# A change to a kernel

A Trainium2 kernel in raw Bass. Each change is traced through the code before it is run; then its result is given, and at the end why.

## The inputs

The reference program's inputs, by name, type and shape:

~~~text
x: float32 [6250, 256]
src: int32 [200000]
dst: int32 [200000]
edge_weight: float32 [200000]
L0_gnn_weight: float32 [256, 256]
L0_gnn_bias: float32 [256]
L0_mix_Wq: float32 [256, 256]
L0_mix_bq: float32 [256]
L0_mix_Wk: float32 [256, 256]
L0_mix_bk: float32 [256]
L0_mix_Wv: float32 [256, 256]
L0_mix_bv: float32 [256]
L0_mix_Wo: float32 [256, 256]
L0_mix_bo: float32 [256]
L0_mix_W1: float32 [256, 1024]
L0_mix_b1: float32 [1024]
L0_mix_W2: float32 [1024, 256]
L0_mix_b2: float32 [256]
L0_mix_ln1_g: float32 [256]
L0_mix_ln1_b: float32 [256]
L0_mix_ln2_g: float32 [256]
L0_mix_ln2_b: float32 [256]
L0_ffn_gamma: float32 [256]
L0_ffn_beta: float32 [256]
L0_ffn_Wr: float32 [256, 8]
L0_ffn_br: float32 [8]
L0_ffn_W1: float32 [8, 256, 512]
L0_ffn_b1: float32 [8, 512]
L0_ffn_W2: float32 [8, 512, 256]
L0_ffn_b2: float32 [8, 256]
~~~

## The kernel

This version passes the check below. Parts that the changes do not touch are left out, as marked.

~~~python
import concourse.bass as bass
from concourse import mybir
from contextlib import ExitStack
F32 = mybir.dt.float32
BF16 = mybir.dt.bfloat16
F16 = mybir.dt.float16
F32R = mybir.dt.float32r
I32 = mybir.dt.int32
I16 = mybir.dt.int16
U32 = mybir.dt.uint32
ALU = mybir.AluOpType
ACT = mybir.ActivationFunctionType
AX = mybir.AxisListType.X
ds = bass.ds
P = 128
N = 6250
NE = 200000
D = 256
KC = D // P
NH = 8
DH = D // NH
FF = 1024
FC = FF // P
E = 8
H = 512
HC = H // P
EPS = 1e-5
NB = -(-N // P)
LASTN = N - (NB - 1) * P
GB = 4
FULL = NB // GB
# ... lines 32 to 85 left out
def local(g, s):
    return s - (BEGIN + g * EVERY)
TOPK = 2
PT = 2 * P
CAP = NB * P + PT
# ... lines 91 to 103 left out
def wait(eng, sem, value, passed=None):
# ... lines 105 to 108 left out
class Chain:
    def __init__(self, eng, sem, passed=None):
        self.eng, self.sem, self.base, self.off, self.k, self.passed = eng, sem, 0, 0, 0, passed
    def __call__(self, ins, apart=False):
        self.k += 1
        ins.then_inc(self.sem, 1)
        (wait_apart if apart else wait)(self.eng, self.sem, self.off + (self.base + self.k), self.passed)
# ... lines 116 to 146 left out
WHOLE = float(1 << 23)
def program(nc, x, src, dst, edge_weight, gnn_w, gnn_b, Wq, bq, Wk, bk, Wv, bv, Wo, bo,
# ... lines 149 to 155 stand in the diff
    with ctx:
        def sem(name):
            return ctx.enter_context(nc.semaphore(name))
        def alloc(stack, name, shape, dt=F32):
            return stack.enter_context(nc.sbuf_tensor(name, shape, dt))
# ... lines 161 to 164 left out
        b1_cols = alloc(ctx, "b1_cols", [P, E, HC])
        ps = [ctx.enter_context(nc.psum_tensor(f"ps{i}", [P, 512], F32)) for i in range(8)]
        early = ExitStack()
        wg_sb = alloc(early, "wg_sb", [P, KC, D])
        wkv_sb = alloc(early, "wkv_sb", [P, KC, 2 * D])
        wq_sb = alloc(early, "wq_sb", [P, KC, D])
        wo_sb = alloc(early, "wo_sb", [P, KC, D])
        w1_sb = alloc(early, "w1_sb", [P, KC, FF])
        w2_sb = alloc(early, "w2_sb", [P, FC, D])
        bkv_b = alloc(early, "bkv_b", [P, 2 * D])
        row_b = alloc(early, "row_b", [P, 7, D])
# ... lines 176 to 183 stand in the diff
        stats = alloc(early, "stats", [P, GB, 6])
        gmv = alloc(early, "gmv", [P, GB, 2])
        grs = alloc(early, "grs", [P, GB])
        fmv = alloc(early, "fmv", [P, GB, 2])
        frs = alloc(early, "frs", [P, GB])
# ... lines 189 to 198 left out
        before = alloc(sorting, "before", [P, JT, JT, CH], BF16)
        fresh = alloc(sorting, "fresh", [P, CH, NB + 1])
        k16 = alloc(sorting, "k16", [P, 2])
        zeros = alloc(sorting, "zeros", [P, 800], BF16)
# ... lines 203 to 236 left out
        xn1 = alloc(sorting, "xn1", [P, GB, D])
        xnT1 = alloc(sorting, "xnT1", [P, KC, GB * P])
# ... lines 239 to 250 left out
        rows = [alloc(early, f"rows{h}", [P, HALF, D]) for h in range(ROWS)]
        hot = [alloc(early, f"hot{h}", [P, HALF, P]) for h in range(HOTS)]
# ... lines 253 to 264 stand in the diff
        tmp = qneg[:, :, :].rearrange("p c n -> p (c n)").rearrange("p (t d) -> p t d", d=D)
        fin = alloc(early, "fin", [P, GB, D])
        h1 = alloc(early, "h1", [P, GB, D])
        hT = xnT
        uT = alloc(early, "uT", [P, FC, GB * P])
# ... lines 270 to 273 left out
        R = alloc(early, "R", [P, NB + 1, D])
# ... lines 275 to 296 left out
        either = alloc(late, "either", [P, GB, E])
# ... lines 298 to 326 left out
        xb = [work[:, 3 + k, :].rearrange("p (t d) -> p t d", d=D) for k in range(2)]
# ... lines 328 to 330 left out
        mixw_in = sem("mixw_in")
# ... lines 332 to 342 left out
        z_ready = sem("z_ready")
# ... lines 344 to 355 left out
        xn_done = sem("xn_done")
        tr_done = sem("tr_done")
        trc_done = sem("trc_done")
        kv_done = sem("kv_done")
# ... lines 360 to 373 left out
        kvbd_done = sem("kvbd_done")
        iota_done = sem("iota_done")
# ... lines 376 to 398 stand in the diff
        qphi_done = sem("qphi_done")
        att_done = sem("att_done")
        attn_done = sem("attn_done")
        wo_done = sem("wo_done")
        var1_done = sem("var1_done")
# ... lines 404 to 408 left out
        relu_done = sem("relu_done")
# ... lines 410 to 449 left out
        xb_in = [sem(f"xb_in{k}") for k in range(2)]
# ... lines 451 to 454 left out
        MIXW_DMAS = 18
        LATE_DMAS = 4
        SCAT_ALL = NQ * CH // STREAMS * 16
        STORES = 16 * (FULL + 1)
        EARLY = (3, 4, 6, 7)
        LATER = (5, 0, 1, 2)
        def flagged(q, k, kept):
            if kept:
                return flags[:, ds(q, 1), :].rearrange("p a (j b c) -> p (a j) b c", b=NB, c=CH)
# ... lines 464 to 466 left out
        def blocks(g):
            return GB if g < FULL else 1
        def stores_before(g, k):
            return 16 * len(range(k, g + 1, 3))
        def sends_before(g, k):
            return sum(16 * TOPK * blocks(n) for n in range(k, g + 1, ZB))
# ... lines 473 to 476 left out
        def _(sp):
# ... lines 478 to 483 left out
            def load_x(to, g, nb, done):
                if nb == GB:
                    sp.dma_start(to[:, :, :], x[ds(g * (GB * P), GB * P), :].rearrange("(t p) d -> p t d", p=P)).then_inc(done, 16)
                else:
                    sp.dma_start(to[0:LASTN, 0, :], x[FULL * GB * P:N, :]).then_inc(done, 16)
            load_x(xin, 0, GB, x_in)
            for w, a in ((wg_sb[:, :, :], gnn_w), (wkv_sb[:, :, 0:D], Wk), (wkv_sb[:, :, D:2 * D], Wv),
                         (wq_sb[:, :, :], Wq), (wo_sb[:, :, :], Wo), (w1_sb[:, :, :], W1), (w2_sb[:, :, :], W2)):
                sp.dma_start(w, a.rearrange("(c p) n -> p c n", p=P)).then_inc(mixw_in, 16)
            for n, a in enumerate((bo, b2, ln1_g, ln1_b, ln2_g, ln2_b, gnn_b)):
                sp.dma_start(row_b[:, n, :], a.partition_broadcast(P)).then_inc(mixw_in, 16)
            sp.dma_start(bkv_b[:, 0:D], bk.partition_broadcast(P)).then_inc(mixw_in, 16)
            sp.dma_start(bkv_b[:, D:2 * D], bv.partition_broadcast(P)).then_inc(mixw_in, 16)
# ... lines 497 to 512 stand in the diff
            table = slots[0:NSLOT, :].rearrange("(g p) c -> p g c", p=P)
            def load_slots(w):
                n = min(WT, NG - w * WT)
                if w >= 2:
                    sp.wait_ge(conv_done, w)
                lo = FIRST if w == 0 else 0
# ... lines 519 to 544 stand in the diff
                sp.dma_start(br_b[:, :], br.partition_broadcast(P)).then_inc(late_in, 16)
                sp.dma_start(router_f[:, :, :], Wr.rearrange("(c p) n -> p c n", p=P)).then_inc(late_in, 16)
                for e in EARLY:
                    load_expert(e)
            def store_resid(g):
                row = g * (GB * P)
                sp.wait_ge(mix_done, g + 1)
                sp.dma_start(resid[row:row + blocks(g) * P, :].rearrange("(t p) d -> p t d", p=P),
                             fin[:, 0:blocks(g), :]).then_inc(resid_stored, 16)
# ... lines 554 to 575 stand in the diff
                if s == LOADED + 1:
                    first_tail_loads()
            store_resid(FULL)
            def store_v(g):
                row = g * (GB * P)
                sp.wait_ge(v_done, g + 1)
                if g < FULL:
                    sp.dma_start(out[row:row + GB * P, :].rearrange("(t p) d -> p t d", p=P),
                                 y[g % 3][:, :, :]).then_inc(v_stored[g % 3], 16)
                else:
# ... lines 586 to 592 stand in the diff
                    sp.wait_ge(v_stored[g % 3], stores_before(g - 3, g % 3))
                    load_rows(y[g % 3], resid, g, y_in[g % 3])
            store_v(0)
            load_xb(2)
            sp.wait_ge(resid_stored, STORES)
# ... lines 598 to 605 left out
            def load_pair(i):
# ... lines 607 to 615 left out
                row = sp.value_load(row_i[0:1, i:i + 1], min_val=0, max_val=E * CAP)
                sp.dma_start(zt[i % RING][:, :, :], routed[ds(row, PT), :].rearrange("(t p) c -> p t c", p=P)).then_inc(zt_in[i % RING], 16)
# ... lines 618 to 633 left out
        def _(pool):
            seq = Chain(pool, pool_seq)
            pool.memset(zeros[:, :], 0.0).then_inc(z_ready, 1)
# ... lines 637 to 641 left out
            pool.iota(blank[:, :, :].rearrange("p t c -> p (t c)").bitcast(I16).rearrange("p (t c) -> p t c", c=RECW)[:, :, RECW - 1],
                      [[1, ZW0 // RECW]], base=0, channel_multiplier=0).then_inc(z_ready, 1)
# ... lines 644 to 689 left out
            pool.wait_ge(sup_stored, STORES)
# ... lines 691 to 760 left out
        def _(pe):
            pe.wait_ge(consts, 1)
            pe.wait_ge(z_ready, 1)
# ... lines 764 to 784 left out
            pe.matmul(counts, lhsT=zeros[:, 0:P], rhs=zeros[:, 0:NB * CH], start=False, stop=True).then_inc(tot_done, 1)
# ... lines 786 to 788 left out
            def transposes(nb, source, banks, done):
                for c in range(KC):
                    for j in range(nb):
                        last = pe.transpose(ps[banks[c]][:, j * P:(j + 1) * P], source[:, j, c * P:(c + 1) * P], ident[:, :])
                last.then_inc(done, 1)
# ... lines 794 to 834 left out
            def products(i, j):
                if j == 0:
                    pe.wait_ge(trc_done, i + 1)
                if j >= 2 or not (isinstance(i, int) and i == 0):
                    pe.wait_ge(sup_read, i * GB + (j - 1))
                for c in range(KC):
                    last = pe.matmul(ps[5 + j % 2][:, 0:D], lhsT=xnT1[:, c, j * P:(j + 1) * P], rhs=wg_sb[:, c, :],
                                     start=(c == 0), stop=(c == KC - 1))
                last.then_inc(sup_done, 1)
            def turn(i, nb):
                pe.wait_ge(xn_done, i + 1)
                if not (isinstance(i, int) and i == 0):
                    pe.wait_ge(trc_done, i)
                transposes(nb, xn1, (4, 7), tr_done)
# ... lines 849 to 863 left out
            pe.wait_ge(mixw_in, 16 * MIXW_DMAS)
# ... lines 865 to 874 left out
            def sum_half(s):
                h, o = s % ROWS, s % HOTS
                pe.wait_ge(hot_done, s + 1)
                for q in range(UNITS):
# ... lines 879 to 881 left out
                    for t in range(2):
# ... lines 883 to 901 stand in the diff
                n = P if b < NB - 1 else LASTN
# ... lines 903 to 905 left out
                                     rhs=vaug[0:n, b % 2, c, 0:P + 1], start=False, stop=False, skip_group_check=True)
# ... lines 907 to 916 stand in the diff
                T = nb * P
# ... lines 918 to 922 left out
                for hh in range(KC):
                    pe.matmul(ps[6 + hh][:, 0:T], lhsT=kvbd[:, hh, :], rhs=qphi[:, hh, 0:T], start=True, stop=True)
                    last = pe.matmul(ps[4 + hh][:, 0:T], lhsT=ksel[:, hh, :], rhs=qphi[:, hh, 0:T], start=True, stop=True)
# ... lines 926 to 933 left out
            def hidden(n, nb, chunks):
                T = nb * P
                if 0 in chunks:
                    pe.wait_ge(trhc_done, n + 1)
                for f in chunks:
                    if f >= 2:
                        pe.wait_ge(relu_done, n * FC + (f - 1))
                    for c in range(KC):
                        last = pe.matmul(ps[4 + f % 2][:, 0:T], lhsT=w1_sb[:, c, f * P:(f + 1) * P], rhs=hT[:, c, 0:T],
                                         start=(c == 0), stop=(c == KC - 1))
                    last.then_inc(ff1_done, 1)
            def contracted(n, j, nb):
                if j == 0:
                    pe.wait_ge(relu_done, n * FC + FC)
                for f in range(FC):
                    last = pe.matmul(ps[6 + j // 2][:, (j % 2) * D:(j % 2 + 1) * D], lhsT=uT[:, f, j * P:(j + 1) * P],
                                     rhs=w2_sb[:, f, :], start=(f == 0), stop=(f == FC - 1))
# ... lines 951 to 963 stand in the diff
                    accumulate(NB - 1)
                    pe.matmul(ps[7][:, 0:2 * (P + 4)], lhsT=ones[:, :], rhs=nought[:, 0:2 * (P + 4)],
                              start=False, stop=True).then_inc(kvacc_done, 1)
                for g in range(FULL + 1):
                    l, nb = local(g, s), blocks(g)
# ... lines 969 to 972 left out
                            contracted(g, j, nb)
# ... lines 974 to 986 stand in the diff
                        attention(g, nb, g)
# ... lines 988 to 1005 left out
            def ranked(g, nb):
                pe.wait_ge(mask_done, g + 1)
                row = either[:, 0:nb, :].rearrange("p t e -> p (t e)")
                pe.matmul(ps[7][:, 0:nb * E], lhsT=tri_l[:, :], rhs=row, start=True, stop=True)
                pe.matmul(ps[7][:, GB * E:(GB + nb) * E], lhsT=ones[:, :], rhs=row, start=True, stop=True).then_inc(rank_done, 1)
# ... lines 1011 to 1076 left out
        def _(act):
            act.wait_ge(z_ready, 2)
# ... lines 1079 to 1092 left out
            def copy_transposed(n, nb, banks, wait, to, done):
                T = nb * P
                act.wait_ge(wait, n + 1)
                for c in range(KC):
                    last = act.activation(to[:, c, 0:T], ps[banks[c]][:, 0:T], ACT.Copy)
                last.then_inc(done, 1)
# ... lines 1099 to 1107 left out
            def count(q):
                if not (isinstance(q, int) and q == 0):
                    act.wait_ge(t1v_done, q)
                act.activation(nrun[:, :, 1:NB + 1], tally[:, ds(q * CH, CH), :], ACT.Copy,
# ... lines 1112 to 1114 left out
            def take(i, j, nb):
# ... lines 1116 to 1119 left out
                if j == nb - 1:
                    act.wait_ge(sup_read, i * GB + nb)
                    act.dma_start(support[ds(i * (GB * P), nb * P), :].rearrange("(t p) d -> p t d", p=P),
                                  sup_sb[:, 0:nb, :]).then_inc(sup_stored, 16)
            def deviate(i, nb):
                act.wait_ge(var_done, i + 1)
                act.activation(frs[:, 0:nb], fmv[:, 0:nb, 1], ACT.Sqrt, bias=eps_col[:, 0:1]).then_inc(std_done, 1)
            def normalise(i, nb):
# ... lines 1128 to 1133 stand in the diff
            def pair(i, nb, nxt, kept):
                if not (isinstance(i, int) and i == 0):
# ... lines 1136 to 1144 left out
                if nxt:
                    normalise(i + 1, nxt)
# ... lines 1147 to 1152 stand in the diff
            deviate(0, GB)
            normalise(0, GB)
            copy_transposed(0, GB, (4, 7), tr_done, xnT1, trc_done)
# ... lines 1156 to 1168 left out
            def keys(b):
                if b >= 2:
                    act.wait_ge(acc_done, b - 1)
                act.wait_ge(kraw_done, b + 1)
# ... lines 1173 to 1179 stand in the diff
                if s + AHEAD_HOT < STEPS_G:
# ... lines 1181 to 1188 stand in the diff
                        for f in range((l - 9) * 4, (l - 8) * 4):
# ... lines 1190 to 1197 stand in the diff
                            act.activation(qneg[:, hh, 0:nb * P], qneg[:, hh, 0:nb * P], ACT.Exp).then_inc(qexp_done, 1)
                    if l == 6:
                        act.wait_ge(var1_done, g + 1)
                        act.activation(grs[:, 0:nb], gmv[:, 0:nb, 1], ACT.Sqrt, bias=eps_col[:, 0:1]).then_inc(std1_done, 1)
                    if l == 8:
                        copy_transposed(g, nb, (6, 7), trh_done, hT, trhc_done)
                    if l == 14:
                        act.wait_ge(var2_done, g + 1)
                        act.activation(frs[:, 0:nb], fmv[:, 0:nb, 1], ACT.Sqrt, bias=eps_col[:, 0:1]).then_inc(std2_done, 1)
            def turned(g):
                T = blocks(g) * P
                act.wait_ge(zt_done, g + 1)
                for c in range(KC):
                    last = act.activation(zT[:, c, 0:T], ps[4 + c][:, 0:T], ACT.Copy)
                last.then_inc(ztc_done, 1)
            def deviation(g):
                nb = blocks(g)
                act.wait_ge(var_t, g + 1)
                act.activation(lrs[:, g % 2, 0:nb], lrs[:, g % 2, 0:nb], ACT.Sqrt).then_inc(std_t, 1)
            def odds(g):
                nb = blocks(g)
# ... lines 1219 to 1248 left out
            def take_up(i):
# ... lines 1250 to 1255 left out
                act.activation(w1_sel[q][:, :], w_all[:, ds(e, 1), 0, :].rearrange("p e n -> p (e n)"), ACT.Copy).then_inc(w1_done, 1)
# ... lines 1257 to 1276 left out
        def _(dve):
# ... lines 1278 to 1300 left out
            def flag(q, k, n, kept=False):
                if not kept:
                    dve.wait_ge(oh_read, n - 1)
                dve.tensor_tensor(out=flagged(q, k, kept),
                                  in0=bkt[:, ds(q * BATCH, BATCH)].rearrange("p (j c) -> p j c", c=CH)[:, :, None, :].to_broadcast([P, JT, NB, CH]),
                                  in1=iota_b[:, None, :, :].to_broadcast([P, JT, NB, CH]), op=ALU.is_equal).then_inc(oh_done, 1)
# ... lines 1307 to 1317 left out
            dve.tensor_tensor(out=gspan[:, 1, :], in0=gspan[:, 0, :], in1=gcount[:, :], op=ALU.subtract).then_inc(gspan_done, 1)
# ... lines 1319 to 1332 left out
            def locate(q):
# ... lines 1334 to 1342 left out
                seq(dve.scalar_tensor_tensor(out=reach[:, :, :], in0=first[:, :, :], scalar=k16[:, 0:1], in1=shift[:, :, :],
                                             op0=ALU.is_le, op1=ALU.mult))
# ... lines 1345 to 1351 left out
            def position(q, k, kept):
                b3 = bkt[:, ds(q * BATCH, BATCH)].rearrange("p (j c) -> p j c", c=CH)
                dve.tensor_tensor(out=same[:, :, :, :], in0=b3[:, :, None, :].to_broadcast([P, JT, JT, CH]),
                                  in1=b3[:, None, :, :].to_broadcast([P, JT, JT, CH]), op=ALU.is_equal)
                dve.wait_ge(oh_read, q + (NQ + 1))
                dve.scalar_tensor_tensor(out=rank[:, :, :], in0=first[:, :, 0:NB].rearrange("p c b -> p b c"), scalar=float(RUN),
                                         in1=ps[1][:, 0:NB * CH].rearrange("p (b c) -> p b c", c=CH),
                                         op0=ALU.mult, op1=ALU.add).then_inc(t1v_done, 1)
                dve.wait_ge(t1v_done, q + 1)
                seq(dve.tensor_tensor(out=marks[:, :, 0:NB, :], in0=flagged(q, k, kept),
                                      in1=rank[:, None, :, :].to_broadcast([P, JT, NB, CH]), op=ALU.mult))
                seq(dve.tensor_tensor(out=marks[:, :, NB:MROWS, :], in0=same[:, :, :, :], in1=before[:, :, :, :], op=ALU.mult))
# ... lines 1364 to 1369 left out
                dve.tensor_tensor(out=high_b[:, :], in0=pos_i[:, :], in1=low_i[:, :], op=ALU.subtract)
                seq(dve.tensor_copy(out=low_b[:, :], in_=low_i[:, :]))
            def spread_out(q, k):
# ... lines 1373 to 1375 left out
                seq(dve.tensor_tensor(out=place[:, :, :, :], in0=low3.to_broadcast([P, JT, RUN, CH]),
                                      in1=iota_r[:, None, :, :].to_broadcast([P, JT, RUN, CH]), op=ALU.is_equal))
                dve.tensor_tensor(out=piece[:, :, :, :], in0=high3.to_broadcast([P, JT, KP, CH]),
                                  in1=iota_k[:, None, :, :].to_broadcast([P, JT, KP, CH]), op=ALU.is_equal)
                dve.tensor_tensor(out=spread[:, :, :, :, :].rearrange("p j r f c -> p (j r) f c"),
                                  in0=place[:, :, :, :].rearrange("p j r c -> p (j r) c")[:, :, None, :].to_broadcast([P, JT * RUN, NF, CH]),
                                  in1=fields[:, ds(q * JT, JT), :, :].rearrange("p j f c -> p j (f c)")[:, :, None, :].to_broadcast([P, JT, RUN, NF * CH]),
                                  op=ALU.mult).then_inc(op_done, 1)
            def moments(source, nb, m, done):
                for j in range(nb):
                    last = dve.bn_stats(out=stats[:, j, :], in_=source[:, j, :])
                seq(last, apart=True)
                for j in range(nb):
                    last = dve.bn_aggr(out=m[:, j, :], in_=stats[:, j, :])
                last.then_inc(done, 1)
# ... lines 1391 to 1398 stand in the diff
                if not kept:
                    flag(i * 2 + 1, 1, i * 2 + (NQ + 1))
# ... lines 1401 to 1404 left out
                if nxt:
                    dve.wait_ge(x_in, i * 16 + 32)
                    moments(xin, nxt, fmv, var_done)
# ... lines 1408 to 1415 left out
            dve.wait_ge(mixw_in, 16 * MIXW_DMAS)
            dve.wait_ge(x_in, 16)
            moments(xin, GB, fmv, var_done)
# ... lines 1419 to 1422 left out
            def close_keys():
                dve.wait_ge(kvacc_done, 1)
                for c in range(KC):
                    o = c * (P + 4)
                    seq(dve.tensor_copy(out=ksum[:, c:c + 1], in_=ps[7][:, o + P:o + P + 1]))
                    seq(dve.scalar_tensor_tensor(out=kvbd[:, c, :], in0=bkv_b[:, D + c * P:D + (c + 1) * P], scalar=ksum[:, c:c + 1],
                                                 in1=ps[7][:, o:o + P], op0=ALU.mult, op1=ALU.add))
                    dve.tensor_tensor(out=kvbd[:, c, :], in0=kvbd[:, c, :], in1=blockones[:, :], op=ALU.mult)
                for c in range(KC):
                    last = dve.tensor_scalar(out=ksel[:, c, :], in0=blockones[:, :], scalar1=ksum[:, c:c + 1], scalar2=None, op0=ALU.mult)
                last.then_inc(kvbd_done, 1)
            def wide(row, nb):
                return row_b[:, row:row + 1, :].to_broadcast([P, nb, D])
# ... lines 1436 to 1457 left out
            def select(s):
# ... lines 1459 to 1462 left out
                dve.tensor_tensor(out=is_low[h][:, :, :], in0=iota_x[:, :, :],
                                  in1=t_low[a][:, None, col:col + HALF].to_broadcast([P, P, HALF]), op=ALU.is_equal).then_inc(is_low_done, 1)
            def carry_on(s):
# ... lines 1466 to 1468 left out
                for q in range(UNITS):
                    for t in range(2):
                        g = s * HALF + q * 2 + t
                        there = R[:, ds(where[q * 2 + t], 1), :].rearrange("p a d -> p (a d)")
                        if g:
                            dve.wait_ge(carried, g)
# ... lines 1475 to 1489 stand in the diff
            def phi(b):
                dve.wait_ge(kexp_done, b + 1)
                if b >= 2:
# ... lines 1493 to 1511 stand in the diff
                for hh in range(KC):
                    dve.tensor_scalar(out=qneg[:, hh, 0:T], in0=ps[4 + hh][:, 0:T], scalar1=bq_col[:, hh:hh + 1], scalar2=0.0,
                                      op0=ALU.add, op1=ALU.min).then_inc(qneg_done, 1)
                    last = dve.tensor_scalar(out=qphi[:, hh, 0:T], in0=ps[4 + hh][:, 0:T], scalar1=bq_col[:, hh:hh + 1], scalar2=0.0,
                                             op0=ALU.add, op1=ALU.max)
                seq(last)
                for hh in range(KC):
                    dve.wait_ge(qexp_done, n * KC + (hh + 1))
                    last = dve.tensor_tensor(out=qphi[:, hh, 0:T], in0=qphi[:, hh, 0:T], in1=qneg[:, hh, 0:T], op=ALU.add)
                last.then_inc(qphi_done, 1)
            def weigh_heads(n, nb, step):
                T = nb * P
                if step == 0:
                    dve.wait_ge(att_done, n + 1)
                    for hh in range(KC):
                        last = dve.tensor_scalar(out=attnT[:, hh, 0:T], in0=ps[4 + hh][:, 0:T], scalar1=1e-6, scalar2=None, op0=ALU.add)
                    seq(last)
                    dve.reciprocal(out=attnT[:, 0, 0:T], in_=attnT[:, 0, 0:T])
                else:
                    seq(dve.reciprocal(out=attnT[:, 1, 0:T], in_=attnT[:, 1, 0:T]))
                    for hh in range(KC):
                        last = dve.tensor_tensor(out=attnT[:, hh, 0:T], in0=ps[6 + hh][:, 0:T], in1=attnT[:, hh, 0:T], op=ALU.mult)
                    last.then_inc(attn_done, 1)
            def add_halves(nb, to, base, banks):
                for q in range(-(-nb // 2)):
                    w = min(2, nb - 2 * q)
                    last = dve.tensor_tensor(out=to[:, 2 * q:2 * q + w, :], in0=base[:, 2 * q:2 * q + w, :],
                                             in1=ps[banks + q][:, 0:w * D].rearrange("p (t d) -> p t d", d=D), op=ALU.add)
                return last
            def layer_norm(n, nb, t, m, r, std_ready, rows_gb, to):
                dve.wait_ge(std_ready, n + 1)
                seq(dve.reciprocal(out=r[:, 0:nb], in_=r[:, 0:nb]))
                for j in range(nb):
                    last = dve.scalar_tensor_tensor(out=t[:, j, :], in0=t[:, j, :], scalar=m[:, j, 0:1], in1=row_b[:, rows_gb[0], :],
                                                    op0=ALU.subtract, op1=ALU.mult)
                seq(last)
                for j in range(nb):
                    last = dve.scalar_tensor_tensor(out=to[:, j, :], in0=t[:, j, :], scalar=r[:, j:j + 1], in1=row_b[:, rows_gb[1], :],
                                                    op0=ALU.mult, op1=ALU.add)
                return last
            def finish(g, nb):
                seq(layer_norm(g, nb, fin, fmv, frs, std2_done, (4, 5), fin))
                dve.wait_ge(xf_in, g * 16 + 16)
                dve.tensor_tensor(out=fin[:, 0:nb, :], in0=fin[:, 0:nb, :], in1=xf[:, 0:nb, :], op=ALU.add).then_inc(mix_done, 1)
            for s in range(STREAMS):
                dve.wait_ge(scattered[s], SCAT_ALL)
            dve.wait_ge(sup_stored, STORES)
# ... lines 1559 to 1562 left out
            convert(0, FIRST)
# ... lines 1564 to 1570 stand in the diff
                last = dve.tensor_copy(out=dest_i[:, k * w:(k + 1) * w], in_=ps[k][:, 0:w])
            last.then_inc(dest_done, 1)
            dve.wait_ge(dest_done, 1)
            dve.wait_ge(r_zero, 16)
            select(2)
            for s in range(STEPS_G):
# ... lines 1577 to 1579 left out
                if s % WIN == 1 and s // WIN + 1 < NWIN:
# ... lines 1581 to 1588 stand in the diff
                for g in range(FULL + 1):
                    l, nb = local(g, s), blocks(g)
# ... lines 1591 to 1595 left out
                    if l == 14:
                        dve.wait_ge(fin_read, g + 1)
# ... lines 1598 to 1610 stand in the diff
                        seq(add_halves(nb, tmp, xn, 4))
                        moments(tmp, nb, gmv, var1_done)
                    if l == 7:
                        layer_norm(g, nb, tmp, gmv, grs, std1_done, (2, 3), h1).then_inc(h1_done, 1)
                    if l == 9:
                        dve.wait_ge(trh_done, g + 1)
                        dve.tensor_tensor(out=h1[:, 0:nb, :], in0=h1[:, 0:nb, :], in1=wide(1, nb), op=ALU.add)
            def read(g):
                k, nb = g % 3, blocks(g)
                dve.wait_ge(xb_in[g % 2], 16 * (g // 2 + 1))
                dve.wait_ge(y_in[k], 16 * (g // 3 + 1))
                base = xb[g % 2]
                seq(dve.tensor_tensor(out=base[:, 0:nb, :], in0=R[:, g * GB:g * GB + nb, :], in1=base[:, 0:nb, :], op=ALU.add))
                dve.scalar_tensor_tensor(out=y[k][:, 0:nb, :], in0=base[:, 0:nb, :], scalar=0.0, in1=y[k][:, 0:nb, :],
                                         op0=ALU.max, op1=ALU.add).then_inc(v_done, 1)
            def spread_of(g):
                k, nb = g % 3, blocks(g)
# ... lines 1628 to 1630 left out
                seq(last, apart=True)
# ... lines 1632 to 1634 left out
                dve.tensor_scalar(out=lrs[:, g % 2, 0:nb], in0=lmv[:, g % 2, 0:nb, 1], scalar1=1.0 + EPS, scalar2=EPS * EPS,
                                  op0=ALU.mult, op1=ALU.add).then_inc(var_t, 1)
            def norm(g):
                nb = blocks(g)
# ... lines 1639 to 1643 left out
                for j in range(nb):
                    last = dve.scalar_tensor_tensor(out=z[:, j, 0:D], in0=y[g % 3][:, j, :], scalar=lmv[:, k, j, 0:1],
                                                    in1=lrow_b[:, 0, :], op0=ALU.subtract, op1=ALU.mult)
                seq(last)
                for j in range(nb):
                    last = dve.scalar_tensor_tensor(out=z[:, j, 0:D], in0=z[:, j, 0:D], scalar=lrs[:, k, j:j + 1],
                                                    in1=lrow_b[:, 1, :], op0=ALU.mult, op1=ALU.add)
                last.then_inc(z_done, 1)
            def prefer(n):
                nb = blocks(n)
                dve.wait_ge(logit_done, n + 1)
                seq(dve.tensor_tensor(out=logit[:, 0:nb, :], in0=ps[6][:, 0:nb * E].rearrange("p (t e) -> p t e", e=E),
                                      in1=br_b[:, None, :].to_broadcast([P, nb, E]), op=ALU.add), apart=True)
# ... lines 1657 to 1662 left out
                dve.tensor_tensor(out=gw[:, 0:nb, 0], in0=top[:, 0:nb, 1], in1=top[:, 0:nb, 0], op=ALU.subtract).then_inc(gap_done, 1)
# ... lines 1664 to 1758 left out
            def choose(i):
# ... lines 1760 to 1765 left out
                dve.tensor_copy(out=b1_sel[q][:, :], in_=b1_cols[:, ds(e, 1), :].rearrange("p e f -> p (e f)")).then_inc(picked, 1)
# ... lines 1767 to 1826 left out
~~~

## The check

Each version is built for the chip and then run in the instruction-level simulator with its race detector on. The run must end, and the outputs must be finite and agree with the reference within bounds. A version can fail by a data race, a semaphore race, a deadlock, NaN or inf, wrong values, a read of memory that it has not written, or a refusal by the build. The simulator fills memory that was never written with NaN and refuses most reads of bytes that still belong to an earlier tile.

## Change 1, to the kernel above

~~~diff
--- before.py
+++ after.py
@@ -149,7 +149,8 @@
             W1, b1, W2, b2, ln1_g, ln1_b, ln2_g, ln2_b, gamma, beta, Wr, br, eW1, eb1, eW2, eb2, out):
     support = nc.dram_tensor("support", (NB * P, D), F32).ap()
     slots = nc.dram_tensor("slots", (NSLOT + STREAMS * DUMP, RECW), BF16).ap()
-    xnb = nc.dram_tensor("xnb", (NB * P, D), F32).ap()
+    xnr = nc.dram_tensor("xnr", (NB * P, D), F32).ap()
+    xnt = nc.dram_tensor("xnt", ((FULL + 1) * P, KC * GB * P), F32).ap()
     resid = nc.dram_tensor("resid", (NB * P, D), F32).ap()
     routed = nc.dram_tensor("routed", (E * CAP + PT, ZW), F32).ap()
     ctx = ExitStack()
@@ -176,8 +177,6 @@
         bq_col = alloc(early, "bq_col", [P, KC])
         b1_col = alloc(early, "b1_col", [P, FC])
         blockones = alloc(early, "blockones", [P, P])
-        mv = alloc(early, "mv", [P, NB, 2])
-        rstd = alloc(early, "rstd", [P, NB])
         kvbd = alloc(early, "kvbd", [P, KC, P])
         ksum = alloc(early, "ksum", [P, KC])
         ksel = alloc(early, "ksel", [P, KC, P])
@@ -253,12 +252,13 @@
         is_low = [alloc(early, f"is_low{h}", [P, P, HALF], BF16) for h in range(2)]
         iota_x = alloc(early, "iota_x", [P, P, HALF], BF16)
         nought = alloc(early, "nought", [P, 2 * (P + 4)])
-        apart = alloc(early, "apart", [P, 432 - E * HC])
-        xa = alloc(early, "xa", [P, GB, D])
+        apart = alloc(early, "apart", [P, 432 - E * HC + 160])
+        qT = alloc(early, "qT", [P, KC, GB * P])
         xf = alloc(early, "xf", [P, GB, D])
         xn = alloc(early, "xn", [P, GB, D])
-        xb2 = alloc(early, "xb2", [P, GB, D])
+        kT1 = alloc(early, "kT1", [P, KC, GB * P])
         xnT = alloc(early, "xnT", [P, KC, GB * P])
+        kT = (xnT, kT1)
         qneg = alloc(early, "qneg", [P, KC, GB * P])
         qphi = alloc(early, "qphi", [P, KC, GB * P])
         attnT = xnT
@@ -376,23 +376,19 @@
         flags_done = sem("flags_done")
         flags_summed = sem("flags_summed")
         dest_done = sem("dest_done")
-        xa_in = sem("xa_in")
+        kt_in = sem("kt_in")
+        qt_in = sem("qt_in")
+        xn_in = sem("xn_in")
+        xnr_stored = sem("xnr_stored")
+        xnt_stored = sem("xnt_stored")
         xf_in = sem("xf_in")
         conv_done = sem("conv_done")
         is_low_done = sem("is_low_done")
         hot_done = sem("hot_done")
-        kxn_done = sem("kxn_done")
-        ktr_done = sem("ktr_done")
-        ktrc_done = sem("ktrc_done")
         scale_done = sem("scale_done")
         summed = sem("summed")
         carried = sem("carried")
         r_zero = sem("r_zero")
-        xn2_done = sem("xn2_done")
-        xnb_ready = sem("xnb_ready")
-        xnb_stored = sem("xnb_stored")
-        tr2_done = sem("tr2_done")
-        trc2_done = sem("trc2_done")
         q_done = sem("q_done")
         qneg_done = sem("qneg_done")
         qexp_done = sem("qexp_done")
@@ -497,16 +493,28 @@
             with nc.allow_non_contiguous_dma(reason="bias columns, a few kilobytes"):
                 sp.dma_start(bq_col[:, :], bq.rearrange("(c p) -> p c", p=P)).then_inc(mixw_in, 16)
                 sp.dma_start(b1_col[:, :], b1.rearrange("(c p) -> p c", p=P)).then_inc(mixw_in, 16)
+            def keep_rows(g, nb):
+                sp.dma_start(xnr[ds(g * (GB * P), nb * P), :].rearrange("(t p) d -> p t d", p=P),
+                             xn1[:, 0:nb, :]).then_inc(xnr_stored, 16)
+            def keep_turned(g):
+                sp.wait_ge(trc_done, g + 1)
+                sp.dma_start(xnt[ds(g * P, P), :], xnT1[:, :, :].rearrange("p c n -> p (c n)")).then_inc(xnt_stored, 16)
             with sp.Fori(1, FULL) as g:
                 sp.wait_ge(xn_done, g)
                 load_x(xin, g, GB, x_in)
+                keep_rows(g - 1, GB)
+                keep_turned(g - 1)
             sp.wait_ge(xn_done, FULL)
             load_x(xin, FULL, 1, x_in)
+            keep_rows(FULL - 1, GB)
+            keep_turned(FULL - 1)
+            sp.wait_ge(xn_done, FULL + 1)
+            keep_rows(FULL, 1)
+            keep_turned(FULL)
             sp.wait_ge(op_done, KEPT)
             sp.wait_ge(oh_read, NQ + KEPT)
-            sp.wait_ge(z_ready, 1)
-            sp.dma_start(R[:, :, :].rearrange("p a d -> p (a d)").bitcast(BF16).rearrange("p (a w) -> p a w", w=800),
-                         zeros[:, None, :].to_broadcast([P, (NB + 1) * D // 400, 800])).then_inc(r_zero, 16)
+            sp.wait_ge(mixw_in, 16 * MIXW_DMAS)
+            sp.dma_start(R[:, :, :], row_b[:, 6:7, :].to_broadcast([P, NB + 1, D])).then_inc(r_zero, 16)
             for s in range(STREAMS):
                 sp.wait_ge(scattered[s], SCAT_ALL)
             sp.wait_ge(sup_stored, STORES)
@@ -519,26 +527,33 @@
                 sp.dma_start(raws[w % 2][:, lo:n, :], table[:, w * WT + lo:w * WT + n, :]).then_inc(raw_in[w % 2], 16)
             sp.dma_start(raws[0][:, 0:FIRST, :], table[:, 0:FIRST, :]).then_inc(first_in, 16)
             load_slots(0)
-            load_x(xa, 0, GB, xa_in)
+            sp.wait_ge(xnt_stored, STORES)
+            sp.wait_ge(xnr_stored, STORES)
+            def load_turned(to, g, done):
+                T = blocks(g) * P
+                sp.dma_start(to[:, :, 0:T], xnt[g * P:(g + 1) * P, :].rearrange("p (c n) -> p c n", c=KC)[:, :, 0:T]).then_inc(done, 16)
+            load_turned(kT[0], 0, kt_in)
+            load_turned(kT[1], 1, kt_in)
             load_slots(1)
-            load_x(xf, 0, GB, xf_in)
+            load_turned(qT, 0, qt_in)
             with nc.allow_non_contiguous_dma(reason="bias columns, a few kilobytes"):
                 for e in range(E):
                     sp.dma_start(b1_cols[:, e, :], eb1[e, :].rearrange("(f p) -> p f", p=P)).then_inc(cols_in, 16)
             def load_rows(to, a, g, done):
                 row = g * (GB * P)
                 sp.dma_start(to[:, 0:blocks(g), :], a[row:row + blocks(g) * P, :].rearrange("(t p) d -> p t d", p=P)).then_inc(done, 16)
+            load_rows(xn, xnr, 0, xn_in)
+            load_x(xf, 0, GB, xf_in)
             def load_expert(e):
                 for n, (w, chunks) in enumerate(((eW1, KC), (eW2, HC))):
                     sp.dma_start(w_all[:, e, n, :].rearrange("p (c n) -> p c n", c=chunks),
                                  w[e, :, :].rearrange("(c p) n -> p c n", p=P)).then_inc(weights_in, 16)
             def first_tail_loads():
                 sp.wait_ge(ff2_done, FULL + 1)
-                sp.wait_ge(xnb_stored, STORES)
                 sp.wait_ge(resid_stored, 16 * FULL)
                 for g in range(3):
                     if g < 2:
-                        load_rows(xb[g], xnb, g, xb_in[g])
+                        load_rows(xb[g], xnr, g, xb_in[g])
                     load_rows(y[g], resid, g, y_in[g])
                 for k, a in enumerate((gamma, beta)):
                     sp.dma_start(lrow_b[:, k, :], a.partition_broadcast(P)).then_inc(late_in, 16)
@@ -554,22 +569,18 @@
             for s in range(STEPS_G + 2):
                 for b in kv_at(s):
                     g = b // GB + 1
-                    if b % GB == 0 and g <= FULL:
-                        sp.wait_ge(kxn_done, g)
-                        load_x(xa, g, blocks(g), xa_in)
-                    if b % GB == 0 and g == FULL + 1:
-                        sp.wait_ge(kxn_done, g)
-                        load_x(xa, 0, GB, xa_in)
+                    if b % GB == 0 and 2 <= g <= FULL:
+                        sp.wait_ge(kv_done, (g - 1) * GB)
+                        load_turned(kT[g % 2], g, kt_in)
                 if s % WIN == 2 and s // WIN + 2 < NWIN:
                     load_slots(s // WIN + 2)
                 for g in range(FULL + 1):
-                    if local(g, s) == -1:
-                        row = g * (GB * P)
-                        sp.wait_ge(xnb_ready, g + 1)
-                        sp.dma_start(xnb[row:row + blocks(g) * P, :].rearrange("(t p) d -> p t d", p=P),
-                                     xb2[:, 0:blocks(g), :]).then_inc(xnb_stored, 16)
-                        if g < FULL:
-                            load_x(xa, g + 1, blocks(g + 1), xa_in)
+                    if local(g, s) == 2 and g < FULL:
+                        sp.wait_ge(q_done, g + 1)
+                        load_turned(qT, g + 1, qt_in)
+                    if local(g, s) == 7 and g < FULL:
+                        sp.wait_ge(var1_done, g + 1)
+                        load_rows(xn, xnr, g + 1, xn_in)
                     if local(g, s) == 18 and g < FULL:
                         store_resid(g)
                         load_x(xf, g + 1, blocks(g + 1), xf_in)
@@ -586,7 +597,7 @@
                     sp.dma_start(out[row:N, :], y[g % 3][0:LASTN, 0, :]).then_inc(v_stored[g % 3], 16)
             def load_xb(g):
                 if g <= FULL:
-                    load_rows(xb[g % 2], xnb, g, xb_in[g % 2])
+                    load_rows(xb[g % 2], xnr, g, xb_in[g % 2])
             def load_y(g):
                 if g <= FULL:
                     sp.wait_ge(z_done, g - 2)
@@ -883,19 +894,14 @@
                         last = pe.matmul(ps[q][:, t * D:(t + 1) * D], lhsT=hot[o][:, q * 2 + t, :], rhs=rows[h][:, q * 2 + t, :],
                                          start=True, stop=True)
                     last.then_inc(summed, 1)
-            def turn_keys(g):
-                pe.wait_ge(kxn_done, g + 1)
-                if g:
-                    pe.wait_ge(ktrc_done, g)
-                transposes(blocks(g), xn, (4, 5), ktr_done)
             def key_value(b):
                 g, j = b // GB, b % GB
-                pe.wait_ge(ktrc_done, g + 1)
+                pe.wait_ge(kt_in, g * 16 + 16)
                 if b:
                     pe.wait_ge(kraw_done, b)
                     pe.wait_ge(v_read, b)
                 for c in range(KC):
-                    last = pe.matmul(ps[6][:, :], lhsT=xnT[:, c, j * P:(j + 1) * P], rhs=wkv_sb[:, c, :],
+                    last = pe.matmul(ps[6][:, :], lhsT=kT[g % 2][:, c, j * P:(j + 1) * P], rhs=wkv_sb[:, c, :],
                                      start=(c == 0), stop=(c == KC - 1))
                 last.then_inc(kv_done, 1)
             def accumulate(b):
@@ -907,10 +913,12 @@
                 last.then_inc(acc_done, 1)
             def query(n, nb):
                 T = nb * P
-                pe.wait_ge(trc2_done, n + 1)
+                pe.wait_ge(qt_in, n * 16 + 16)
+                if n:
+                    pe.wait_ge(relu_done, n * FC)
                 for hh in range(KC):
                     for c in range(KC):
-                        last = pe.matmul(ps[4 + hh][:, 0:T], lhsT=wq_sb[:, c, hh * P:(hh + 1) * P], rhs=xnT[:, c, 0:T],
+                        last = pe.matmul(ps[4 + hh][:, 0:T], lhsT=wq_sb[:, c, hh * P:(hh + 1) * P], rhs=qT[:, c, 0:T],
                                          start=(c == 0), stop=(c == KC - 1))
                 last.then_inc(q_done, 1)
             def attention(n, nb, prev):
@@ -951,13 +959,10 @@
                 if j == nb - 1:
                     last.then_inc(ff2_done, 1)
             pe.matmul(ps[7][:, 0:2 * (P + 4)], lhsT=ones[:, :], rhs=nought[:, 0:2 * (P + 4)], start=True, stop=False)
-            turn_keys(0)
             for s in range(STEPS_G):
                 sum_half(s)
                 for b in kv_at(s):
                     key_value(b)
-                    if b % GB == GB - 1:
-                        turn_keys(b // GB + 1)
                     if b:
                         accumulate(b - 1)
                 if s == KV_LAST + 1:
@@ -974,13 +979,6 @@
                     if l == 12:
                         for j in range(2, nb):
                             contracted(g, j, nb)
-                    if l == -1:
-                        pe.wait_ge(xn2_done, g + 1)
-                        if g:
-                            pe.wait_ge(relu_done, g * FC)
-                        else:
-                            pe.wait_ge(ktrc_done, FULL + 1)
-                        transposes(nb, xn, (4, 5), tr2_done)
                     if l == 0:
                         query(g, nb)
                     if l == 2:
@@ -1128,6 +1126,7 @@
                 act.wait_ge(scale_done, i + 1)
                 if not (isinstance(i, int) and i == 0):
                     act.wait_ge(tr_done, i)
+                    act.wait_ge(xnr_stored, i * 16)
                 for j in range(nb):
                     last = act.activation(xn1[:, j, :], xin[:, j, :], ACT.Identity, bias=shift1[:, j:j + 1], scale=frs[:, j:j + 1])
                 last.then_inc(xn_done, 1)
@@ -1147,6 +1146,7 @@
                 if nb or nxt:
                     count(i * 2 + 2)
                 if nxt:
+                    act.wait_ge(xnt_stored, i * 16 + 16)
                     copy_transposed(i + 1, nxt, (4, 7), tr_done, xnT1, trc_done)
                     take(i + 1, 0, nxt)
             count(0)
@@ -1173,7 +1173,6 @@
                 act.activation(vaug[:, b % 2, :, 0:P], ps[6][:, D:2 * D].rearrange("p (c e) -> p c e", c=KC), ACT.Copy).then_inc(v_read, 1)
                 act.activation(kneg[:, b % 2, :], kraw[:, b % 2, :], ACT.Exp)
                 act.activation(krelu[:, b % 2, :], kraw[:, b % 2, :], ACT.Relu).then_inc(kexp_done, 1)
-            copy_transposed(0, GB, (4, 5), ktr_done, xnT, ktrc_done)
             for s in range(AHEAD_HOT):
                 weigh_edges(s)
             for s in range(STEPS_G):
@@ -1181,8 +1180,6 @@
                     weigh_edges(s + AHEAD_HOT)
                 for b in kv_at(s):
                     keys(b)
-                    if b % GB == GB - 1:
-                        copy_transposed(b // GB + 1, blocks(b // GB + 1), (4, 5), ktr_done, xnT, ktrc_done)
                 for g in range(FULL + 1):
                     l, nb = local(g, s), blocks(g)
                     if l == 9 or l == 10:
@@ -1190,8 +1187,6 @@
                             act.wait_ge(ff1_done, g * FC + (f + 1))
                             act.activation(uT[:, f, 0:nb * P], ps[4 + f % 2][:, 0:nb * P], ACT.Relu,
                                            bias=b1_col[:, f:f + 1]).then_inc(relu_done, 1)
-                    if l == -1:
-                        copy_transposed(g, nb, (4, 5), tr2_done, xnT, trc2_done)
                     if l == 1:
                         for hh in range(KC):
                             act.wait_ge(qneg_done, g * KC + (hh + 1))
@@ -1391,8 +1386,6 @@
             def normalise(i, nb):
                 dve.wait_ge(std_done, i + 1)
                 seq(dve.reciprocal(out=frs[:, 0:nb], in_=frs[:, 0:nb]))
-                dve.tensor_copy(out=mv[:, ds(i * GB, nb), :], in_=fmv[:, 0:nb, :])
-                dve.tensor_copy(out=rstd[:, ds(i * GB, nb)], in_=frs[:, 0:nb])
                 dve.scalar_tensor_tensor(out=shift1[:, 0:nb], in0=fmv[:, 0:nb, 0], scalar=-1.0, in1=frs[:, 0:nb],
                                          op0=ALU.mult, op1=ALU.mult).then_inc(scale_done, 1)
             def pair(i, nb, nxt, kept):
@@ -1475,15 +1468,6 @@
                         if t == 0:
                             dve.wait_ge(summed, s * UNITS + q + 1)
                         dve.tensor_tensor(out=there, in0=there, in1=ps[q][:, t * D:(t + 1) * D], op=ALU.add).then_inc(carried, 1)
-            def widen_keys(g):
-                dve.wait_ge(xa_in, g * 16 + 16)
-                if g:
-                    dve.wait_ge(ktr_done, g)
-                for j in range(blocks(g)):
-                    b = g * GB + j
-                    last = dve.tensor_scalar(out=xn[:, j, :], in0=xa[:, j, :], scalar1=mv[:, b, 0:1], scalar2=rstd[:, b:b + 1],
-                                             op0=ALU.subtract, op1=ALU.mult)
-                last.then_inc(kxn_done, 1)
             def keys(b):
                 dve.wait_ge(kv_done, b + 1)
                 dve.tensor_tensor(out=kraw[:, b % 2, :], in0=ps[6][:, 0:D], in1=bkv_b[:, 0:D], op=ALU.add).then_inc(kraw_done, 1)
@@ -1493,19 +1477,6 @@
                     dve.wait_ge(acc_done, b - 1)
                 dve.scalar_tensor_tensor(out=kphi[:, b % 2, :], in0=kneg[:, b % 2, :], scalar=1.0, in1=krelu[:, b % 2, :],
                                          op0=ALU.min, op1=ALU.add).then_inc(kphi_done, 1)
-            def widen(n, nb):
-                dve.wait_ge(xa_in, (FULL + 1 + n) * 16 + 16)
-                if n == 0:
-                    dve.wait_ge(ktr_done, FULL + 1)
-                for j in range(nb):
-                    b = n * GB + j
-                    last = dve.tensor_scalar(out=xn[:, j, :], in0=xa[:, j, :], scalar1=mv[:, b, 0:1], scalar2=rstd[:, b:b + 1],
-                                             op0=ALU.subtract, op1=ALU.mult)
-                last.then_inc(xn2_done, 1)
-                dve.wait_ge(xn2_done, n + 1)
-                if n:
-                    dve.wait_ge(xnb_stored, n * 16)
-                dve.tensor_tensor(out=xb2[:, 0:nb, :], in0=xn[:, 0:nb, :], in1=wide(6, nb), op=ALU.add).then_inc(xnb_ready, 1)
             def queries(n, nb):
                 T = nb * P
                 dve.wait_ge(q_done, n + 1)
@@ -1564,7 +1535,6 @@
             dve.tensor_scalar(out=gflags[0:NB, :], in0=iota_g[0:NB, :], scalar1=gcol[0:NB, 0:1],
                               scalar2=None, op0=ALU.is_ge).then_inc(flags_done, 1)
             dve.memset(vaug[:, :, :, P:P + 1], 1.0)
-            widen_keys(0)
             dve.wait_ge(flags_summed, 1)
             for k in range(NPART):
                 w = NG // NPART
@@ -1581,8 +1551,6 @@
                     convert(s // WIN + 1)
                 for b in kv_at(s):
                     keys(b)
-                    if b % GB == 0 and b // GB < FULL:
-                        widen_keys(b // GB + 1)
                     phi(b)
                 if s == KV_LAST + 1:
                     close_keys()
@@ -1598,13 +1566,12 @@
                         moments(fin, nb, fmv, var2_done)
                     if l == (17 if g < FULL else 16):
                         finish(g, nb)
-                    if l == -2:
-                        widen(g, nb)
                     if l == 1:
                         queries(g, nb)
                     if l in (3, 4):
                         weigh_heads(g, nb, l - 3)
                     if l == 5:
+                        dve.wait_ge(xn_in, g * 16 + 16)
                         seq(dve.tensor_tensor(out=xn[:, 0:nb, :], in0=xn[:, 0:nb, :], in1=wide(0, nb), op=ALU.add))
                     if l == 6:
                         dve.wait_ge(wo_done, g + 1)
~~~

### Trace

1. The diff, in order.
 - DRAM `xnb` becomes `xnr` and `xnt`.
 - `mv` and `rstd` go; `apart` grows by 160 floats.
 - `xa` becomes `qT`, `xb2` becomes `kT1`, and `kT = (xnT, kT1)`.
 - New semaphores: `kt_in`, `qt_in`, `xn_in`, `xnr_stored`, `xnt_stored`. The `xa`, `xnb` and re-transposing ones go.
 - SP: `keep_rows`, `keep_turned`; R is filled from `row_b[:, 6:7, :]` instead of `zeros`; new turned loads; `xb` loads come from `xnr`.
 - PE: `turn_keys` and the `l == -1` transposes go; `key_value` reads `kT[g % 2]`, `query` reads `qT`.
 - ACT: waits on `xnr_stored` and `xnt_stored`; re-transposed copies go.
 - DVE: `widen_keys`, `widen` and the `mv`/`rstd` copies go; `l == 5` waits on `xn_in`.

2. Space. `mv` held 49*2*4 = 392 bytes and `rstd` 49*4 = 196; padded to multiples of 32 they are 416 and 224, together 640. `apart` grows by 160*4 = 640. `qT` and `kT1` are 2*512*4 = 4096 bytes each, as `xa` and `xb2` were (4*256*4 = 4096). Later addresses stay put under that padding.

3. Does `xn1` get overwritten while `keep_rows` reads it? SP waits `xn_done >= g`, then issues `keep_rows(g - 1)`. ACT writes group i after `act.wait_ge(xnr_stored, i * 16)`. For i = 1 it needs 16, which is store 0; for i = 12 it needs 192, stores 0 to 11. Store i is issued only after `xn_done >= i + 1`, which follows that wait, so only one store is outstanding. Closed.

4. Does `xnT1` get overwritten? Before `copy_transposed(i + 1, ...)` ACT waits `xnt_stored >= i * 16 + 16`. `keep_turned(i)` waits `trc_done >= i + 1`, signalled by copy i. For i = 0 copy 0 stands before the loop; SP iteration 1 needs `xn_done` 1 and `trc_done` 1, then stores, and ACT goes on. At i = 11 ACT needs 192, met by `keep_turned(FULL - 1)` after the loop. No cycle shows here, and increments are again separated.

5. The last group. `keep_turned(FULL)` writes all 1024 columns though T = 128; the other columns hold group 11's data, which was written. `load_turned` reads only 0:T, so nothing wrong is used. Final totals are 13*16 = 208 = `STORES` for both semaphores, and SP waits for both before reloading.

6. R. `sp.wait_ge(mixw_in, 16 * MIXW_DMAS)` covers `row_b`. The DMA broadcasts [P, 1, 256] to [P, 50, 256], fp32 to fp32. `gnn_b` was added once through `wide(6, nb)`; now R starts with it and `read(g)` adds R to `xnr`. The value is the same sum. DVE's `r_zero` wait covers the write.

7. `kt_in`, the key loads. SP issues
 `load_turned(kT[0], 0, kt_in)`
 `load_turned(kT[1], 1, kt_in)`
 back to back, with no wait between. Each adds 16 to the same semaphore. PE waits `pe.wait_ge(kt_in, g * 16 + 16)`. For g = 0 that is 16. Can the second load's increments help to reach 16? Both DMAs are in flight together. The Trainium skill's DMA page says a DMA runs on up to 16 engines that finish independently, completion is not FIFO per issuing engine, and two DMAs in flight on one semaphore can let the wait pass before the first has landed. Eight increments of load 0 and eight of load 1 make 16, or load 1's sixteen alone.
 Does anything else order them? The SP waits before them concern `xnt_stored` and `xnr_stored`, both complete beforehand. `load_slots(1)` comes after. PE's other waits in `key_value(0)` are none, since `if b:` skips b = 0. So the matmul may read `kT[0]`, that is `xnT`, before it is filled.

8. Later trips of `kt_in`. At b = 4 the line `2 <= g <= FULL` gives g = 2; SP waits `kv_done >= 4` and loads `kT[0]`, still under `kt_in`. PE's wait for group 1 is 32, and nothing made SP wait for load 1 first; loads 1 and 2 can be in flight together. Thus 32 is also ambiguous. At g = 12 SP waits `kv_done >= 44`, while load 11 was issued at b = 40; the same overlap of neighbours holds to the end. The buffer itself is safe from overwriting: group g - 2's matmuls end at `kv_done = (g - 1) * GB`.

9. Contrast with the other new semaphores. `qt_in`: load g + 1 is issued after `q_done >= g + 1`, and `query(g)` itself waited for `qt_in >= g * 16 + 16`, so one load is in flight. `xn_in`: load g + 1 follows `var1_done >= g + 1`, which follows DVE's `xn_in` wait at `l == 5`. `add_halves` reads `xn` and `seq` closes it before `moments`. Both close.

10. Banks. `query` writes banks 4 and 5 after `relu_done >= n * FC`, which stood before the removed transposes. For n = 0 the removed `ktrc_done` wait belonged to key transposes that no longer exist. `attnT` and `hT` alias `kT[0]`; their writes start in the mixing steps after DVE's `close_keys`, whose `kvacc_done` follows all keys.

11. Could the stores from `xn1` and `xnT1` meet reuse of that memory? SP's store waits stand after `load_slots(0)`, and DVE's start waits on `scattered` and `sup_stored`. Whether `raws` or the DVE tiles lie over those buffers depends on allocations in left-out lines. This stays open and carries no verdict.

12. Weighing. The `kt_in` fault is in printed lines and holds on every schedule as an ambiguity: the first wait for 16 can be met by either of two unordered DMAs. The race detector is expected to report it as a semaphore race. A data race on `kT[0]` is the same fault's other face; reuse of `xnT1` is only possible. The forecast is a failure over the semaphore.

Verdict before the run: it fails with a semaphore race (chance of passing: 8 in 100).

### Result

The version failed with a semaphore race.

~~~text
SemaphoreRace: PE (I-10239) waits for semaphore $150 kt_in >= 16, which can be met by SP (I-130) (incremented it to 16) and also by SP (I-131) (incremented it to 32): on hardware the wait may pass after either.
~~~

## Trying a fix

Step 7 names the fault: `I-130` and `I-131` are the back-to-back loads into `kT[0]` and `kT[1]`, and either can bring `$150 kt_in` to the 16 that PE's `I-10239` awaits. Step 8's later pairs share the slip. Each buffer needs its own semaphore and count.

~~~diff
--- before.py
+++ after.py
@@ -377,5 +377,5 @@
         flags_summed = sem("flags_summed")
         dest_done = sem("dest_done")
-        kt_in = sem("kt_in")
+        kt_in = [sem(f"kt_in{k}") for k in range(2)]
         qt_in = sem("qt_in")
         xn_in = sem("xn_in")
@@ -533,6 +533,6 @@
                 T = blocks(g) * P
                 sp.dma_start(to[:, :, 0:T], xnt[g * P:(g + 1) * P, :].rearrange("p (c n) -> p c n", c=KC)[:, :, 0:T]).then_inc(done, 16)
-            load_turned(kT[0], 0, kt_in)
-            load_turned(kT[1], 1, kt_in)
+            load_turned(kT[0], 0, kt_in[0])
+            load_turned(kT[1], 1, kt_in[1])
             load_slots(1)
             load_turned(qT, 0, qt_in)
@@ -572,5 +572,5 @@
                     if b % GB == 0 and 2 <= g <= FULL:
                         sp.wait_ge(kv_done, (g - 1) * GB)
-                        load_turned(kT[g % 2], g, kt_in)
+                        load_turned(kT[g % 2], g, kt_in[g % 2])
                 if s % WIN == 2 and s // WIN + 2 < NWIN:
                     load_slots(s // WIN + 2)
@@ -897,5 +897,5 @@
             def key_value(b):
                 g, j = b // GB, b % GB
-                pe.wait_ge(kt_in, g * 16 + 16)
+                pe.wait_ge(kt_in[g % 2], 16 * (g // 2 + 1))
                 if b:
                     pe.wait_ge(kraw_done, b)
~~~

Load g is the (g // 2 + 1)th on its semaphore, so the counts match. It is issued after `kv_done >= (g - 1) * GB`, which follows every PE wait for load g - 2; one load per semaphore is then in flight. One semaphore is added where several were removed. The remaining risk is a hidden fault, such as the reuse of `xn1` or `xnT1` memory that step 11 leaves open, or a hazard in left-out lines. Chance of passing: 80 in 100.

The patched version passed the check.

The pass confirms that a semaphore per buffer removes the ambiguity in the simulator; the version was not run on a chip. The patch cures the fault and gives up nothing: both prefetches may still overlap. "Each buffer needs its own semaphore" is too strong: SP could instead wait for `kt_in` before issuing each following load, at the cost of that overlap.

## Why change 1 failed

A count identifies a load where every later load's increments on that semaphore are ordered after the wait, or after the increments that the wait counts. Load 1's increments to `kt_in` were ordered after neither. The Trainium skill's DMA page asks for one semaphore per in-flight slot and reports stale partitions measured on trn2 where two DMAs shared one; this kernel was not run there. Before the change, each further `xa` load waited for `kxn_done` or `xnb_ready`, which follow DVE's `xa_in` wait.

The trace in hindsight. Steps 7 and 8 decided it, and both hold; step 8's overlaps of later neighbours are in no message, and the patched version separates them too. Step 11 rested on left-out allocations and waits, and left the reuse of `xn1` and `xnT1` open. The patched version keeps those lines, so the simulator's check raised nothing there; that says nothing about the chip. The stores, sums and banks read as clean in steps 3 to 6, 9 and 10 stand unchanged in the patched version.

To carry over. When a change prefetches two buffers by DMA, check whether the second load's increments are ordered after the consumer's wait for the first load, or after the first load's own increments. If both loads add to one semaphore and neither order holds, the first load's threshold no longer identifies which load landed.
